# A change to a kernel

A Trainium2 kernel in raw Bass. Each change is traced through the code before it is run; then its result is given, and at the end why.

## The inputs

From the reference program:

~~~python
kernel_name = 'mk_lm_tower_d1_tok_ids512_r4_45e92a'
~~~

The reference program's inputs, by name, type and shape:

~~~text
x: int32 [32, 128]
L0_tok_W: float32 [128, 50257]
L0_tok_b: float32 [128]
L0_attn_W_qkv: float32 [128, 384]
L0_attn_b_qkv: float32 [384]
L0_attn_W_out: float32 [128, 128]
L0_attn_b_out: float32 [128]
L0_attn_decay_logits: float32 [8]
L0_attn_ln_g: float32 [128]
L0_attn_ln_b: float32 [128]
L0_ffn_Wgate: float32 [128, 32]
L0_ffn_bgate: float32 [32]
L0_ffn_Wg: float32 [32, 128, 256]
L0_ffn_bg: float32 [32, 256]
L0_ffn_Wu: float32 [32, 128, 256]
L0_ffn_bu: float32 [32, 256]
L0_ffn_Wd: float32 [32, 256, 128]
L0_ffn_bd: float32 [32, 128]
~~~

## The kernel

This version passes the check below. Parts that the changes do not touch are left out, as marked.

~~~python
from contextlib import ExitStack
import concourse.bass as bass
from concourse import mybir
F32 = mybir.dt.float32
BF16 = mybir.dt.bfloat16
I32 = mybir.dt.int32
U32 = mybir.dt.uint32
ALU = mybir.AluOpType
ACT = mybir.ActivationFunctionType
AXX = mybir.AxisListType.X
NOT_EQUAL = ALU.not_equal
P = 128
SEQS = 32
D = 128
HEADS = 8
HD = D // HEADS
E = 32
FF = 256
TOP = 2
TOK = SEQS * P
U = 2
UNITS = SEQS // U
W = U * P
REG = TOK + P
TILES = TOP * TOK // P + E
ROW = D + 2
DUMMY = E * REG
SKIP = 1 << 20
LN_EPS = 1e-5
DEN_EPS = 1e-6
EMB_SCALE = float(D) ** 0.5
ROW_TOKB, ROW_BV, ROW_BOUT, ROW_LNG, ROW_LNB, ROW_BGATE = (D * i for i in range(6))
ROWS_N = 5 * D + E
PADS = 16
BIAS_N = 2 * FF + D
def build(nc, ids, wt, rows, bqk, decay, wqkv, wout, wgate, wgu, wd, ebias, out):
    ctx = ExitStack()
    with ctx:
        def sb(name, shape, dt=F32):
            return ctx.enter_context(nc.sbuf_tensor(name, shape, dt))
        def ps(name, shape, dt=F32):
            return ctx.enter_context(nc.psum_tensor(name, shape, dt))
        def sem(name):
            return ctx.enter_context(nc.semaphore(name))
        xs_dram = nc.dram_tensor("dispatched_rows", [E * REG + P, ROW], F32, kind="Internal").ap()
        y_dram = nc.dram_tensor("expert_rows", [TOP * TOK, D], F32, kind="Internal").ap()
        wgu_sb = sb("wgu_sb", [P, E * 2 * FF])
        wd_sb = sb("wd_sb", [P, E * 2 * D])
        wqkv_sb = sb("wqkv_sb", [P, 3 * D])
        wout_sb = sb("wout_sb", [P, D])
        wgate_sb = sb("wgate_sb", [P, E])
        rows_sb = sb("rows_sb", [P, ROWS_N])
        bqk_sb = sb("bqk_sb", [P, 2])
        dl_sb = sb("dl_sb", [P, 1])
        lam = sb("lam", [P, 2])
# ... lines 56 to 79 left out
        nm2 = sb("nm2", [P, U])
# ... lines 81 to 85 left out
        xn = sb("xn", [P, U, D])
        xnT = sb("xnT", [P, W])
        relu_qk = sb("relu_qk", [P, 2, W])
        exp_qk = sb("exp_qk", [P, 2, W])
        qk = sb("qk", [P, 2, W])
        kd = sb("kd", [P, 2, W])
        qz = sb("qz", [P, U, 4, 2, P])
# ... lines 93 to 101 left out
        aon = sb("aon", [P, U, D])
        hlb = sb("hlb", [P, U, D])
        st2 = sb("st2", [P, U, 6])
        mv2 = sb("mv2", [P, U, 2])
        ln2 = sb("ln2", [P, U])
        rs2 = sb("rs2", [P, U])
        aog = sb("aog", [P, U, D])
        st3 = sb("st3", [P, U, 6])
        mv3 = sb("mv3", [P, U, 2])
        ln3 = sb("ln3", [P, U])
        rs3 = sb("rs3", [P, U])
        rr = sb("rr", [P, 2, TOP, U, ROW])
        x2T = sb("x2T", [P, W])
        lg = sb("lg", [P, U, E])
        mx = sb("mx", [P, U, 8])
# ... lines 117 to 153 left out
        R = 8
# ... lines 155 to 161 left out
        CB = 4
# ... lines 163 to 165 left out
        sc_ps = bank[0:4]
        xnT_ps = bank[4][:, 0:W]
        v_ps = bank[4][:, W:2 * W]
        qk_ps = bank[5]
        nd_ps = bank[6][:, 0:U * HEADS * (HD + 1)].rearrange("p (a f) -> p a f", f=HD + 1)
        oT_ps = bank[6][:, 0:W]
        ao_ps = bank[6][:, W:2 * W]
        x2T_ps = bank[7][:, 0:W]
        lg_ps = bank[7][:, W:W + U * E]
        rk_ps = bank[7][:, W + U * E:W + 2 * U * E]
# ... lines 176 to 196 left out
        nm2_ready = sem("nm2_ready")
        nm3_ready = sem("nm3_ready")
        kd_ready = sem("kd_ready")
        qd_ready = sem("qd_ready")
        qeo_ready = sem("qeo_ready")
        qz_ready = sem("qz_ready")
# ... lines 203 to 205 left out
        aon_ready = sem("aon_ready")
# ... lines 207 to 210 left out
        xn_ready = sem("xn_ready")
        xnT_made = sem("xnT_made")
        xnT_ready = sem("xnT_ready")
        qk_made = sem("qk_made")
        v_made = sem("v_made")
        act_qk = sem("act_qk")
        qk_ready = sem("qk_ready")
        v_ready = sem("v_ready")
        sc_made = sem("sc_made")
# ... lines 220 to 222 left out
        oT_ready = sem("oT_ready")
        ao_made = sem("ao_made")
        st2_ready = sem("st2_ready")
        mv2_ready = sem("mv2_ready")
        ln2_ready = sem("ln2_ready")
        rs2_ready = sem("rs2_ready")
        aog_ready = sem("aog_ready")
        h2_ready = sem("h2_ready")
        st3_ready = sem("st3_ready")
        mv3_ready = sem("mv3_ready")
        ln3_ready = sem("ln3_ready")
        rs3_ready = sem("rs3_ready")
        rr0_ready = sem("rr0_ready")
        rr1_ready = [sem(f"rr1_ready{b}") for b in range(2)]
        x2T_made = sem("x2T_made")
        x2T_ready = sem("x2T_ready")
        lg_made = sem("lg_made")
        lg_ready = sem("lg_ready")
# ... lines 241 to 281 left out
        CONST_POOL = 20
        TAB_STEPS = 23
        block = ctx.enter_context(nc.Block())
        def lap(t, q):
            return t + (q // R + 1)
        def stands_first(eng, passed):
            eng.wait_ge(passed, 1)
        def steps(eng, step, first, last):
            n = (last - first) // 2
            if n > 1:
                with eng.Fori(0, n) as t:
                    for k in range(2):
                        step(t * 2 + (first + k), (first + k) % 2)
            else:
                n = 0
            for i in range(first + 2 * n, last):
                step(i, i % 2)
        def skewed(eng, step):
            step(-1, 1, True, False, False, False, False)
            step(0, 0, True, True, False, False, False)
            step(1, 1, True, True, True, False, False)
            step(2, 0, True, True, True, True, False)
            step(3, 1, True, True, True, True, True)
            steps(eng, lambda i, b: step(i, b, True, True, True, True, True), 4, UNITS - 1)
            step(UNITS - 1, (UNITS - 1) % 2, False, True, True, True, True)
            step(UNITS, UNITS % 2, False, False, True, True, True)
            step(UNITS + 1, (UNITS + 1) % 2, False, False, False, True, True)
            step(UNITS + 2, UNITS % 2, False, False, False, False, True)
        @block.sync
        def _(sp):
            sp.dma_start(ids_sb[:], ids).then_inc(ids_in, 16)
            sp.dma_start(rows_sb[:], rows.rearrange("(a n) -> a n", a=1).broadcast_to([P, ROWS_N])).then_inc(small_in, 16)
            sp.dma_start(bqk_sb[:], bqk).then_inc(small_in, 16)
            sp.dma_start(dl_sb[:], decay).then_inc(small_in, 16)
            sp.dma_start(wqkv_sb[:], wqkv).then_inc(small_in, 16)
            sp.dma_start(wout_sb[:], wout).then_inc(small_in, 16)
            sp.dma_start(wgate_sb[:], wgate).then_inc(small_in, 16)
# ... lines 319 to 331 left out
            def load_tiles(t, reused):
                _, first_rows = nc.values_load_multi_w_load_instructions(tab_b[0:1, bass.ds(t * R, R)], engines=(mybir.EngineType.SP,),
                                                  min_val=0, max_val=DUMMY,
                                                  skip_runtime_bounds_check_because="VectorE keeps them in 0 .. DUMMY")
                for r, row in enumerate(first_rows):
                    if reused:
                        sp.wait_ge(xT_made, t * R + (r + 1 - R))
                        sp.wait_ge(widx_ready, t * R + (r + 1 - R))
                    sp.dma_start(xs[:, r, :], xs_dram[bass.ds(row, P), :]).then_inc(xs_in[r], 16)
# ... lines 341 to 352 left out
        def _(pool):
            n = [0]
            def made(ins):
                n[0] += 1
                ins.then_inc(pool_const, 1)
# ... lines 358 to 385 left out
            def gather(u, b, staged, count):
                pool.tensor_copy(ids_now[:, b, :], ids_sb[:, bass.ds(u * U, U)]).then_inc(staged, 1)
                stands_first(pool, pool_const)
                pool.wait_ge(staged, count)
                for s in range(U):
                    pool.indirect_dma_start(emb[:, b, s, :], None, wt,
                                            bass.IndirectOffsetOnAxis(ap=ids_now[:, b, s:s + 1], axis=0))\
                        .then_inc(emb_in[b][s], 16)
            def add_b(b, arrived):
                for s in range(U):
                    pool.wait_ge(emb_in[b][s], 16 * arrived)
                pool.tensor_tensor(emb[:, b, :, :], emb[:, b, :, :],
                                   rows_sb[:, None, ROW_TOKB:ROW_TOKB + D].broadcast_to([P, U, D]), ALU.add).then_inc(emb_sum, 1)
            def add_lnb(i, b):
                pool.wait_ge(h_ready, i)
                if not isinstance(i, int) or i >= 2:
                    pool.wait_ge(h2_ready, i - 1)
                pool.tensor_tensor(hlb[:], h[:, b, :, :],
                                   rows_sb[:, None, ROW_LNB:ROW_LNB + D].broadcast_to([P, U, D]), ALU.add).then_inc(hlb_ready, 1)
            def scatter(b, count):
                stands_first(pool, pool_const)
                pool.wait_ge(slot_ready[b], count)
                pool.wait_ge(w_ready[b], count)
                pool.wait_ge(rr1_ready[b], count)
                for k in range(TOP):
                    for s in range(U):
                        pool.indirect_dma_start(xs_dram, bass.IndirectOffsetOnAxis(ap=slot[:, b, k, s:s + 1], axis=0),
                                                rr[:, b, k, s, :], None).then_inc(rows_out[b][k * U + s], 16)
            def gather_static(u):
                if u <= 4:
                    gather(u, u % 2, ids_staged_first, u + 1)
                else:
                    gather(u, u % 2, ids_staged[u % 2], (u - 3) // 2)
            def step(i):
                if i + 1 < UNITS:
                    add_b((i + 1) % 2, (i + 1) // 2 + 1)
                if 1 <= i <= UNITS:
                    add_lnb(i, (i - 1) % 2)
                if i + 2 < UNITS:
                    pool.wait_ge(h_ready, i + 1)
                    gather_static(i + 2)
                if i >= 3:
                    scatter((i - 3) % 2, (i - 3) // 2 + 1)
# ... lines 429 to 453 left out
                                        pad_rows[:].rearrange("p a d -> p (a d)"), None).then_inc(pads_out, 16)
            with pool.Fori(1, TILES // R + 1) as t:
                for r in range(R):
                    stands_first(pool, pool_const)
                    pool.wait_ge(y_ready[r], t)
                    pool.indirect_dma_start(y_dram, bass.IndirectOffsetOnAxis(ap=widx[:, r, 1:2].bitcast(U32), axis=0),
                                            ysb[:, r, :], None, bounds_check=TOP * TOK - 1, oob_is_err=False)\
                        .then_inc(y_out[r], 16)
        @block.scalar
        def _(act):
            nc.scalar.preload_act_table_set("natural_log_exp_and_others")
            act.wait_ge(small_in, 16 * 6)
            nc.scalar.activation(lam[:, 0:1], dl_sb[:], ACT.Exp, scale=-1.0).then_inc(act_const, 1)
            act.wait_ge(dve_const, 1)
            def rstd(var, ln, rs, mv_ready, ln_ready, rs_ready, u):
                act.wait_ge(mv_ready, u + 1)
                nc.scalar.activation(ln[:], var[:, :, 1], ACT.Ln, bias=eps_ln[:, 0:1]).then_inc(ln_ready, 1)
                act.wait_ge(ln_ready, u + 1)
                nc.scalar.activation(rs[:], ln[:], ACT.Exp, scale=-0.5).then_inc(rs_ready, 1)
            def make_h(u, b):
                act.wait_ge(emb_sum, u + 1)
                if later(u, 2):
                    act.wait_ge(hlb_ready, u - 1)
                nc.scalar.activation(h[:, b, :, :], emb[:, b, :, :], ACT.Copy, scale=EMB_SCALE).then_inc(h_ready, 1)
            def later(i, k):
                return not isinstance(i, int) or i >= k
            def step(i, b, norm, first, second, third, fourth):
                c = 1 - b
                if third:
                    rstd(mv2, ln2, rs2, mv2_ready, ln2_ready, rs2_ready, i - 2)
                    act.wait_ge(nm2_ready, i - 1)
                    if later(i, 3):
                        act.wait_ge(aog_ready, i - 2)
                    for s in range(U):
                        ins = nc.scalar.activation(aon[:, s, :], ao_ps[:, s * D:(s + 1) * D], ACT.Identity,
                                                   bias=nm2[:, s:s + 1], scale=rs2[:, s:s + 1])
                    ins.then_inc(aon_ready, 1)
                    rstd(mv3, ln3, rs3, mv3_ready, ln3_ready, rs3_ready, i - 2)
                if norm:
                    make_h(i + 1, c)
                if first:
                    act.wait_ge(qk_made, i + 1)
                    if later(i, 1):
                        act.wait_ge(qk_ready, i)
                    for q in range(2):
                        nc.scalar.activation(relu_qk[:, q, :], qk_ps[:, q * W:(q + 1) * W], ACT.Relu,
                                             bias=bqk_sb[:, q:q + 1]).then_inc(act_qk, 1)
                        nc.scalar.activation(exp_qk[:, q, :], qk_ps[:, q * W:(q + 1) * W], ACT.Exp,
                                             bias=bqk_sb[:, q:q + 1]).then_inc(act_qk, 1)
                if third:
                    act.wait_ge(nm3_ready, i - 1)
                    if later(i, 4):
                        for q in range(TOP * U):
                            if b == 0:
                                act.wait_ge(rows_out[b][q], 8 * i - 16)
                            else:
                                act.wait_ge(rows_out[b][q], 8 * i - 24)
                    for s in range(U):
                        ins = nc.scalar.activation(rr[:, b, 0, s, 0:D],
                                                   h2[:, bass.ds(i * U + (s - 2 * U), 1), :].rearrange("p a d -> p (a d)"),
                                                   ACT.Identity, bias=nm3[:, s:s + 1], scale=rs3[:, s:s + 1])
                    ins.then_inc(rr0_ready, 1)
                if norm:
                    rstd(mv1, ln1, rs1, mv1_ready, ln1_ready, rs1_ready, i + 1)
                if first:
                    act.wait_ge(v_made, i + 1)
                    if later(i, 2):
                        act.wait_ge(nd_made, i - 1)
                    for s in range(U):
                        ins = nc.scalar.activation(vx[:, b, s, :, 0:HD],
                                                   v_ps[:, s * D:(s + 1) * D].rearrange("p (a f) -> p a f", f=HD), ACT.Copy)
                    ins.then_inc(v_ready, 1)
                if norm:
                    act.wait_ge(nm1_ready, i + 2)
                    if later(i, 0):
                        act.wait_ge(xnT_made, i + 1)
                    for s in range(U):
                        ins = nc.scalar.activation(xn[:, s, :], h[:, c, s, :], ACT.Identity, bias=nm1[:, s:s + 1],
                                                   scale=rs1[:, s:s + 1])
                    ins.then_inc(xn_ready, 1)
                if first:
                    act.wait_ge(qd_ready, i + 1)
                    if later(i, 1):
                        act.wait_ge(sc_made, 4 * i)
                    for g in range(3, 4):
                        rows_g = slice(32 * g, 32 * g + 32)
                        for q in range(2):
                            ins = nc.scalar.activation(qz[rows_g, :, g, q, :], qd[rows_g, :].rearrange("p (s l) -> p s l", l=P),
                                                       ACT.Copy, scale=par[rows_g, q:q + 1])
                    ins.then_inc(qeo_ready, 1)
                if third:
                    act.wait_ge(x2T_made, i - 1)
                    nc.scalar.activation(x2T[:], x2T_ps, ACT.Copy).then_inc(x2T_ready, 1)
                if norm:
                    act.wait_ge(xnT_made, i + 2)
                    nc.scalar.activation(xnT[:], xnT_ps, ACT.Copy).then_inc(xnT_ready, 1)
                if third:
                    act.wait_ge(rr0_ready, i - 1)
                    nc.scalar.activation(rr[:, b, 1, :, 0:D], rr[:, b, 0, :, 0:D], ACT.Copy).then_inc(rr1_ready[b], 1)
                if second:
                    act.wait_ge(oT_made, i)
                    nc.scalar.activation(oT[:], oT_ps, ACT.Copy).then_inc(oT_ready, 1)
                if third:
                    act.wait_ge(ls_ready, 2 * i - 2)
                    nc.scalar.activation(es[:], ls[:], ACT.Exp).then_inc(es_ready, 1)
            skewed(act, step)
            nc.scalar.preload_act_table(ACT.Silu)
            def evac_xT(j, r):
                act.wait_ge(xT_made, j + 1)
                if not isinstance(j, int) or j >= R:
                    act.wait_ge(gu_made, j - (R - 1))
                nc.scalar.activation(xT[:, r % R, :], xT_ps[r % 2], ACT.Copy).then_inc(xT_ready, 1)
            def silu(j, r):
                act.wait_ge(gu_made, j + 1)
                if not isinstance(j, int) or j >= 2:
                    act.wait_ge(hh_ready, j - 1)
                nc.scalar.activation(sg[:, r % 2, :], gu_ps[r % 2][:, 0:FF], ACT.Silu).then_inc(sg_ready, 1)
            evac_xT(0, 0)
            with act.Fori(0, TILES // R - 1) as t:
                for r in range(R):
                    evac_xT_j = t * R + (r + 1)
                    act.wait_ge(xT_made, evac_xT_j + 1)
                    nc.scalar.activation(xT[:, (r + 1) % R, :], xT_ps[(r + 1) % 2], ACT.Copy).then_inc(xT_ready, 1)
                    act.wait_ge(gu_made, t * R + (r + 1))
                    nc.scalar.activation(sg[:, r % 2, :], gu_ps[r % 2][:, 0:FF], ACT.Silu).then_inc(sg_ready, 1)
# ... lines 579 to 587 left out
        def _(dve):
            V = nc.vector
            n = [0]
            def link(ins):
                n[0] += 1
                ins.then_inc(dve_const, 1)
                dve.wait_ge(dve_const, n[0])
# ... lines 595 to 604 left out
            link(V.reciprocal(lam[:, 1:2], lam[:, 0:1]))
            link(V.tensor_scalar(lam[:, 0:1], lam[:, 1:2], 0.01, 0.99, ALU.mult, ALU.add))
            for c in range(7):
                m = 1 << c
# ... lines 609 to 614 left out
            link(V.tensor_copy(par[:, 1:2], par_i[:]))
            link(V.tensor_scalar(par[:, 0:1], par[:, 1:2], -1.0, 1.0, ALU.mult, ALU.add))
            link(V.tensor_scalar_mul(decq[:], decq[:], 1.0 / float(HD) ** 0.5))
            for q in range(2):
# ... lines 619 to 626 left out
            link(V.tensor_tensor(eb3[q, :], eb3[q, :], ebm[q, :], ALU.subtract))
            link(V.tensor_copy(bias_bf[64:96, :], eb3[64:96, :]))
            V.tensor_copy(sel[:], selp[:, :, None].broadcast_to([P, E, P])).then_inc(bias_ready, 1)
            link(V.tensor_scalar(pad_i[:, 0:1], rowno[:], 2, None, ALU.logical_shift_right))
            link(V.tensor_scalar(pad_i[:, 1:2], rowno[:], 3, None, ALU.bitwise_and))
            link(V.tensor_copy(pad_e[:], pad_i[:, 0:1]))
            link(V.tensor_copy(pad_q[:], pad_i[:, 1:2]))
            link(V.tensor_scalar(padsel[:], iota_e[:], pad_e[:, 0:1], None, ALU.is_equal))
            link(V.tensor_scalar(padq[:], padq[:], pad_q[:, 0:1], None, ALU.add))
            lng = rows_sb[:, None, ROW_LNG:ROW_LNG + D].broadcast_to([P, U, D])
            bgate = rows_sb[:, None, ROW_BGATE:ROW_BGATE + E].broadcast_to([P, U, E])
            def stats(src, st, mv, st_ready, mv_ready, u):
                for s in range(U):
                    ins = V.bn_stats(st[:, s, :], src(s))
                ins.then_inc(st_ready, 1)
                stands_first(dve, bias_ready)
                dve.wait_ge(st_ready, u)
                for s in range(U):
                    ins = V.bn_aggr(mv[:, s, :], st[:, s, :])
                ins.then_inc(mv_ready, 1)
            def later(i, k):
                return not isinstance(i, int) or i >= k
            def negmean(nm, mv, rs, rs_ready, nm_ready, u):
                dve.wait_ge(rs_ready, u)
                V.scalar_tensor_tensor(out=nm[:], in0=mv[:, :, 0], scalar=-1.0, in1=rs[:], op0=ALU.mult,
                                       op1=ALU.mult).then_inc(nm_ready, 1)
            def step(i, b, norm, first, second, third, fourth):
                c = 1 - b
                if third:
                    negmean(nm2, mv2, rs2, rs2_ready, nm2_ready, i - 1)
                if second:
                    mask(0, i - 1)
                if third:
                    dve.wait_ge(aon_ready, i - 1)
                    V.tensor_tensor(aog[:], aon[:], lng, ALU.mult).then_inc(aog_ready, 1)
                    dve.wait_ge(aog_ready, i - 1)
                    dve.wait_ge(hlb_ready, i - 1)
                    V.tensor_tensor(h2[:, bass.ds(i * U - 2 * U, U), :], aog[:], hlb[:], ALU.add).then_inc(h2_ready, 1)
                if second:
                    mask(1, i - 1)
                if third:
                    stands_first(dve, bias_ready)
                    dve.wait_ge(h2_ready, i - 1)
                    stats(lambda s: h2[:, bass.ds(i * U + (s - 2 * U), 1), :].rearrange("p a d -> p (a d)"),
                          st3, mv3, st3_ready, mv3_ready, i - 1)
                if second:
                    mask(2, i - 1)
                if third:
                    negmean(nm3, mv3, rs3, rs3_ready, nm3_ready, i - 1)
                if norm:
                    dve.wait_ge(h_ready, i + 2)
                    stats(lambda s: h[:, c, s, :], st1, mv1, st1_ready, mv1_ready, i + 2)
                if second:
                    mask(3, i - 1)
                if fourth:
                    dve.wait_ge(es_ready, i - 2)
                    V.tensor_reduce(ssum[:], es[:, :, 0:E], AXX, ALU.add).then_inc(ssum_ready, 1)
                    dve.wait_ge(rr0_ready, i - 2)
                    V.tensor_copy(rr[:, c, :, :, D + 1].bitcast(I32), tokid[:, :, bass.ds(i * U - 3 * U, U)])
                    dve.wait_ge(rk_made, i - 2)
                    V.tensor_tensor(rank[:], rk_ps.rearrange("p (s e) -> p s e", e=E),
                                    eoff[:, None, :].broadcast_to([P, U, E]), ALU.add).then_inc(rank_ready, 1)
                if first:
                    dve.wait_ge(act_qk, 4 * i + 4)
                    V.scalar_tensor_tensor(out=qk[:], in0=exp_qk[:], scalar=1.0, in1=relu_qk[:],
                                           op0=ALU.min, op1=ALU.add).then_inc(qk_ready, 1)
                if fourth:
                    dve.wait_ge(ssum_ready, i - 2)
                    V.reciprocal(rsum[:], ssum[:]).then_inc(rsum_ready, 1)
                if norm:
                    negmean(nm1, mv1, rs1, rs1_ready, nm1_ready, i + 2)
                if first:
                    dve.wait_ge(qk_ready, i + 1)
                    if later(i, 1):
                        dve.wait_ge(qeo_ready, i)
                    hi = slice(96, P)
                    V.tensor_tensor(qd[hi, :].rearrange("p (s l) -> p s l", l=P),
                                    qk[hi, 0, :].rearrange("p (s l) -> p s l", l=P),
                                    decq[hi, None, :].broadcast_to([32, U, P]), ALU.mult).then_inc(qd_ready, 1)
                    if later(i, 1):
                        dve.wait_ge(sc_made, 4 * i)
                    query(0)
                if second:
                    dve.wait_ge(nd_made, i)
                    V.tensor_scalar_add(den[:], nd_ps[:, :, HD], DEN_EPS).then_inc(den_ready, 1)
                    dve.wait_ge(den_ready, i)
                    V.reciprocal(rec[:], den[:]).then_inc(rec_ready, 1)
                    dve.wait_ge(rec_ready, i)
                    V.tensor_tensor(o[:].rearrange("p s (a f) -> p (s a) f", f=HD), nd_ps[:, :, 0:HD],
                                    rec[:, :, None].broadcast_to([P, U * HEADS, HD]), ALU.mult).then_inc(o_ready, 1)
                if first:
                    query(1)
                    query(2)
                    V.tensor_tensor(kd[:, b, :].rearrange("p (s l) -> p s l", l=P),
                                    qk[:, 1, :].rearrange("p (s l) -> p s l", l=P),
                                    deck[:, None, :].broadcast_to([P, U, P]), ALU.mult).then_inc(kd_ready, 1)
                if fourth:
                    dve.wait_ge(rsum_ready, i - 2)
                    V.tensor_tensor(rr[:, c, :, :, D].rearrange("p k s -> p s k"), es[:, :, E:E + TOP],
                                    rsum[:, :, None].broadcast_to([P, U, TOP]), ALU.mult).then_inc(w_ready[c], 1)
                    V.tensor_tensor(mpair[:], msum[:, 0, :], msum[:, 1, :], ALU.add).then_inc(mpair_ready, 1)
                    dve.wait_ge(rank_ready, i - 2)
                    for k in range(TOP):
                        V.tensor_tensor(slotp[:, k, :, :], rank[:], mk[:, k, :, :], ALU.mult).then_inc(slotp_ready, 1)
                    dve.wait_ge(mpair_ready, i - 2)
                    V.tensor_tensor(cum[:, c, :], cum[:, b, :], mpair[:], ALU.add).then_inc(cum_ready, 1)
                    dve.wait_ge(slotp_ready, 2 * i - 4)
                    V.tensor_reduce(slotf[:], slotp[:], AXX, ALU.add).then_inc(slotf_ready, 1)
                if fourth:
                    dve.wait_ge(slotf_ready, i - 2)
                    V.tensor_copy(slot[:, c, :, :], slotf[:]).then_inc(slot_ready[c], 1)
                if third:
                    dve.wait_ge(lg_made, i - 1)
                    V.tensor_tensor(lg[:], lg_ps.rearrange("p (s e) -> p s e", e=E), bgate, ALU.add).then_inc(lg_ready, 1)
                    stands_first(dve, bias_ready)
                    dve.wait_ge(lg_ready, i - 1)
                    for s in range(U):
                        V.max(mx[:, s, :], lg[:, s, :]).then_inc(mx_ready, 1)
                    dve.wait_ge(mx_ready, 2 * i - 2)
                    m1 = mx[:, :, 0:1]
                    V.tensor_tensor(ls[:, :, 0:E], lg[:], m1.broadcast_to([P, U, E]), ALU.subtract).then_inc(ls_ready, 1)
                    V.tensor_tensor(ls[:, :, E:E + TOP], mx[:, :, 0:TOP], m1.broadcast_to([P, U, TOP]),
                                    ALU.subtract).then_inc(ls_ready, 1)
                    for s in range(U):
                        V.max_index(mi[:, s, :], mx[:, s, :], lg[:, s, :]).then_inc(mi_ready, 1)
                    dve.wait_ge(mi_ready, 2 * i - 2)
                    V.tensor_copy(mif[:], mi[:, :, 0:TOP]).then_inc(mif_ready, 1)
                    dve.wait_ge(mif_ready, i - 1)
                    for k in range(TOP):
                        V.tensor_tensor(mk[:, k, :, :], iota_e[:, None, :].broadcast_to([P, U, E]),
                                        mif[:, :, k:k + 1].broadcast_to([P, U, E]), ALU.is_equal).then_inc(mk_ready, 1)
                    dve.wait_ge(mk_ready, 2 * i - 2)
                    V.tensor_tensor(msum[:], mk[:, 0, :, :], mk[:, 1, :, :], ALU.add).then_inc(msum_ready, 1)
                if second:
                    dve.wait_ge(ao_made, i)
                    stats(lambda s: ao_ps[:, s * D:(s + 1) * D], st2, mv2, st2_ready, mv2_ready, i)
            def query(g):
                rows_g = slice(32 * g, 32 * g + 32)
                V.tensor_tensor(qz[rows_g, :, g, :, :],
                                qk[rows_g, 0, :].rearrange("p (s q l) -> p s q l", q=1, l=P).broadcast_to([32, U, 2, P]),
                                decqm[rows_g, None, :, :].broadcast_to([32, U, 2, P]), ALU.mult).then_inc(qz_ready, 1)
            def mask(g, u):
                dve.wait_ge(sc_made, u * 4 + (g + 1))
                if later(u, 1):
                    dve.wait_ge(nd_made, u)
                V.tensor_tensor(sm[:, g, :, :], sc_ps[g][:].rearrange("p (a l) -> p a l", l=P),
                                causal[:, None, :].broadcast_to([P, 2 * U, P]), ALU.mult).then_inc(sm_ready, 1)
            skewed(dve, step)
            k = [0]
            def tstep(ins):
                k[0] += 1
                ins.then_inc(tab_step, 1)
                dve.wait_ge(tab_step, k[0])
            dve.wait_ge(cnt_made, 1)
            tstep(V.tensor_copy(cnt[:], cnt_ps))
            tstep(V.tensor_tensor(padrow_f[:], cnt[:], eoff[:], ALU.add))
            tstep(V.tensor_tensor(padrow_f[:], padrow_f[:], padsel[:], ALU.mult))
            tstep(V.tensor_reduce(padbase[:], padrow_f[:], AXX, ALU.add))
            V.tensor_scalar(padidx[:], padq[:], padbase[:, 0:1], None, ALU.add).then_inc(padidx_ready, 1)
            tstep(V.tensor_scalar_add(padblk[:], padbase[:], float(PADS - 1)))
            tstep(V.tensor_copy(padblk_i[:], padblk[:]))
            tstep(V.tensor_scalar(padblk_i[:], padblk_i[:], 4, None, ALU.logical_shift_right))
            tstep(V.tensor_copy(padblk[:], padblk_i[:]))
            V.tensor_scalar(padbidx[:], padq[:, 0:2], padblk[:, 0:1], None, ALU.add).then_inc(padidx_ready, 1)
            tstep(V.tensor_scalar_add(cnt[:], cnt[:], float(P - 1)))
            tstep(V.tensor_copy(cnt_i[:], cnt[:]))
            tstep(V.tensor_scalar(nt_i[:], cnt_i[:], 7, None, ALU.logical_shift_right))
            tstep(V.tensor_copy(ntf[:], nt_i[:]))
            tstep(V.tensor_tensor_scan(endt[:], onesf[:], ntf[:], 0.0, ALU.mult, ALU.add))
            tstep(V.tensor_scalar(passed[:], endt[:], tileno[:, 0:1], None, ALU.is_le))
            tstep(V.tensor_tensor(passn[:], passed[:], ntf[:], ALU.mult))
            tstep(V.tensor_reduce(tab[:, 0:1], passed[:], AXX, ALU.add))
            tstep(V.tensor_reduce(tab[:, 1:2], passn[:], AXX, ALU.add))
            tstep(V.tensor_tensor(tab[:, 1:2], tileno[:], tab[:, 1:2], ALU.subtract))
            tstep(V.tensor_scalar_mul(tab[:, 2:3], tab[:, 0:1], float(REG)))
            tstep(V.tensor_scalar_mul(tab[:, 1:2], tab[:, 1:2], float(P)))
            tstep(V.tensor_tensor(tab[:, 1:2], tab[:, 1:2], tab[:, 2:3], ALU.add))
            tstep(V.tensor_scalar_min(tab[:, 1:2], tab[:, 1:2], float(DUMMY)))
            tstep(V.tensor_scalar_min(tab[:, 0:1], tab[:, 0:1], float(E - 1)))
# ... lines 806 to 809 left out
            def copy_widx(t, r):
                j = t * R + r
                dve.wait_ge(xs_in[r % R], lap(t, r) * 16)
                if later(j, R):
                    dve.wait_ge(y_out[r % R], lap(t, r) * 16 - 16)
                V.tensor_copy(widx[:, r % R, :], xs[:, r % R, D:D + 2]).then_inc(widx_ready, 1)
            def gate(t, r):
                j = t * R + r
                dve.wait_ge(sg_ready, j + 1)
                if later(j, 2):
                    dve.wait_ge(hT_made, j - 1)
                V.tensor_tensor(hh[:, r % 2, :], gu_ps[r % 2][:, FF:2 * FF], sg[:, r % 2, :], ALU.mult).then_inc(hh_ready, 1)
            def evac_hT(t, r):
                j = t * R + r
                dve.wait_ge(hT_made, j + 1)
                if later(j, 2):
                    dve.wait_ge(y_made, j - 1)
                V.tensor_copy(hT[:, r % 2, :], hT_ps[r % 2]).then_inc(hT_ready, 1)
            def evac_y(t, r):
                j = t * R + r
                dve.wait_ge(y_made, j + 1)
                V.tensor_scalar(ysb[:, r % R, :], y_ps[r % 2], widx[:, r % R, 0:1], None, ALU.mult).then_inc(y_ready[r % R], 1)
            def estep(t, r, full):
                if full or r + 1 < TILES:
                    copy_widx(t, r + 1)
                if full or r < TILES:
                    gate(t, r)
                if full or 0 <= r - 1 < TILES:
                    evac_hT(t, r - 1)
                if full or 0 <= r - 2 < TILES:
                    evac_y(t, r - 2)
# ... lines 841 to 848 left out
            for c in range(SEQS // CB):
                q = slice(c * CB, (c + 1) * CB)
                dve.wait_ge(ya_in[c], 16)
                dve.wait_ge(yb_in[c], 16)
                V.tensor_tensor(ya[:, q, :], ya[:, q, :], h2[:, q, :], ALU.add).then_inc(sum1_ready, 1)
                dve.wait_ge(sum1_ready, c + 1)
                V.tensor_tensor(yb[:, q, :], ya[:, q, :], yb[:, q, :], ALU.add).then_inc(sum_ready, 1)
        @block.tensor
        def _(pe):
            M = nc.tensor.matmul
            def later(i, k):
                return not isinstance(i, int) or i >= k
            pe.wait_ge(small_in, 16 * 6)
            pe.wait_ge(pool_const, CONST_POOL)
            pe.wait_ge(bias_ready, 1)
            def step(i, b, norm, first, second, third, fourth):
                c = 1 - b
                if second:
                    pe.wait_ge(kd_ready, i)
                    pe.wait_ge(qz_ready, 3 * i)
                    pe.wait_ge(qeo_ready, i)
                    if later(i, 2):
                        pe.wait_ge(sm_ready, 4 * i - 4)
                    for g in range(4):
                        for s in range(U):
                            ins = M(sc_ps[g][:, s * 2 * P:(s + 1) * 2 * P], kd[:, c, s * P:(s + 1) * P],
                                    qz[:, s, g, :, :].rearrange("p q l -> p (q l)"), start=True, stop=True)
                        ins.then_inc(sc_made, 1)
                if first:
                    pe.wait_ge(xnT_ready, i + 1)
                    if later(i, 1):
                        pe.wait_ge(act_qk, 4 * i)
                    M(qk_ps[:, 0:W], wqkv_sb[:, 0:D], xnT[:], start=True, stop=True)
                    M(qk_ps[:, W:2 * W], wqkv_sb[:, D:2 * D], xnT[:], start=True, stop=True).then_inc(qk_made, 1)
                    for s in range(U):
                        M(v_ps[:, s * D:(s + 1) * D], xnT[:, s * P:(s + 1) * P], wqkv_sb[:, 2 * D:3 * D],
                          start=True, stop=False)
                        ins = M(v_ps[:, s * D:(s + 1) * D], ones_bf[0:96, :], bias_bf[0:96, BIAS_N:BIAS_N + D],
                                start=False, stop=True)
                    ins.then_inc(v_made, 1)
                if fourth:
                    pe.wait_ge(msum_ready, i - 2)
                    pe.wait_ge(lg_ready, i - 2)
                    if later(i, 4):
                        pe.wait_ge(cum_ready, i - 3)
                    M(rk_ps, tri[:], msum[:].rearrange("p s e -> p (s e)"), start=True, stop=False)
                    M(rk_ps.rearrange("p (s e) -> p s e", e=E), ones_bf[:], cum[:, b:b + 1, :].broadcast_to([P, U, E]), start=False, stop=False)
                    M(rk_ps[:, E:2 * E], ones_bf[:], msum[:, 0, :], start=False, stop=True).then_inc(rk_made, 1)
                if second:
                    pe.wait_ge(v_ready, i)
                    if later(i, 2):
                        pe.wait_ge(aon_ready, i - 1)
                    for g in range(4):
                        pe.wait_ge(sm_ready, 4 * i + (g - 3))
                        for s in range(U):
                            for q in range(2):
                                ins = M(nd_ps[:, s * HEADS + 2 * g + q, :], sm[:, g, 2 * s + q, :],
                                        vx[:, c, s, 2 * g + q, :], start=True, stop=True)
                    ins.then_inc(nd_made, 1)
                if third:
                    pe.wait_ge(rr0_ready, i - 1)
                    if later(i, 3):
                        pe.wait_ge(rank_ready, i - 2)
                    for s in range(U):
                        ins = nc.tensor.transpose(x2T_ps[:, s * P:(s + 1) * P], rr[:, b, 0, s, 0:D], ident[:])
                    ins.then_inc(x2T_made, 1)
                if norm:
                    pe.wait_ge(xn_ready, i + 2)
                    if later(i, 0):
                        pe.wait_ge(v_ready, i + 1)
                    for s in range(U):
                        ins = nc.tensor.transpose(xnT_ps[:, s * P:(s + 1) * P], xn[:, s, :], ident[:])
                    ins.then_inc(xnT_made, 1)
                if third:
                    pe.wait_ge(x2T_ready, i - 1)
                    for s in range(U):
                        ins = M(lg_ps[:, s * E:(s + 1) * E], x2T[:, s * P:(s + 1) * P], wgate_sb[:], start=True, stop=True)
                    ins.then_inc(lg_made, 1)
                if second:
                    pe.wait_ge(o_ready, i)
                    for s in range(U):
                        ins = nc.tensor.transpose(oT_ps[:, s * P:(s + 1) * P], o[:, s, :], ident[:])
                    ins.then_inc(oT_made, 1)
                    pe.wait_ge(oT_ready, i)
                    for s in range(U):
                        M(ao_ps[:, s * D:(s + 1) * D], oT[:, s * P:(s + 1) * P], wout_sb[:], start=True, stop=False)
                        ins = M(ao_ps[:, s * D:(s + 1) * D], ones_bf[0:96, :], bias_bf[0:96, BIAS_N + D:BIAS_N + 2 * D],
                                start=False, stop=True)
                    ins.then_inc(ao_made, 1)
            skewed(pe, step)
            pe.wait_ge(cum_ready, UNITS)
            pe.wait_ge(rank_ready, UNITS)
            M(cnt_ps, ones_bf[:], cum[:, (UNITS + 1) % 2, :], start=True, stop=True).then_inc(cnt_made, 1)
            pe.wait_ge(tab_step, TAB_STEPS)
            for q in range(2):
                ins = M(tab_ps[0:1, q * P:(q + 1) * P], tab[:, q:q + 1], ident[:], start=True, stop=True)
            ins.then_inc(tab_made, 1)
            pe.wait_ge(tab_ready, 2)
            pe.wait_ge(experts_in, 16 * 12)
            def trans_x(t, r):
                j = t * R + r
                pe.wait_ge(xs_in[r % R], lap(t, r) * 16)
                if later(j, 2):
                    pe.wait_ge(xT_ready, j - 1)
                nc.tensor.transpose(xT_ps[r % 2], xs[:, r % R, 0:D], ident[:]).then_inc(xT_made, 1)
            def experts(t):
                _, values = nc.values_load_multi_w_load_instructions(tab_e[0:1, bass.ds(t * R, R + 2)], engines=(mybir.EngineType.PE,),
                                              min_val=0, max_val=E - 1,
                                              skip_runtime_bounds_check_because="VectorE keeps them in 0 .. E - 1")
                return {k - 2: v for k, v in enumerate(values)}
            def gate_up(t, r, e):
                j = t * R + r
                pe.wait_ge(xT_ready, j + 1)
                if later(j, 2):
                    pe.wait_ge(hh_ready, j - 1)
                M(gu_ps[r % 2][:], xT[:, r % R, :], wgu_sb[:, bass.ds(e * (2 * FF), 2 * FF)], start=True, stop=False)
                M(gu_ps[r % 2][:], sel[:, bass.ds(e, 1), :].rearrange("p a t -> p (a t)"), bias_bf[:, 0:2 * FF],
                  start=False, stop=True).then_inc(gu_made, 1)
            def trans_h(t, r):
                j = t * R + r
                pe.wait_ge(hh_ready, j + 1)
                if later(j, 2):
                    pe.wait_ge(hT_ready, j - 1)
                for q in range(2):
                    ins = nc.tensor.transpose(hT_ps[r % 2][:, q * P:(q + 1) * P], hh[:, r % 2, q * P:(q + 1) * P], ident[:])
                ins.then_inc(hT_made, 1)
            def down(t, r, e):
                j = t * R + r
                pe.wait_ge(hT_ready, j + 1)
                if later(j, 2):
                    pe.wait_ge(y_ready[(r - 2) % R], lap(t, r - 2))
                for q in range(2):
                    M(y_ps[r % 2], hT[:, r % 2, q * P:(q + 1) * P], wd_sb[:, bass.ds(e * (2 * D) + q * D, D)],
                      start=(q == 0), stop=False)
                M(y_ps[r % 2], sel[:, bass.ds(e, 1), :].rearrange("p a t -> p (a t)"), bias_bf[:, 2 * FF:BIAS_N],
                  start=False, stop=True).then_inc(y_made, 1)
            def estep(t, r, full, e):
                if full or r + 1 < TILES:
                    trans_x(t, r + 1)
                if full or r < TILES:
                    gate_up(t, r, e[r])
                if full or 0 <= r - 1 < TILES:
                    trans_h(t, r - 1)
                if full or 0 <= r - 2 < TILES:
                    down(t, r - 2, e[r - 2])
# ... lines 994 to 1004 left out
def kernel(**inputs):
# ... lines 1006 to 1029 left out
    args = [nc.dram_tensor(k, v.shape, mybir.dt.from_np(v.dtype), kind="ExternalInput").ap() for k, v in arrays.items()]
    args.append(nc.dram_tensor("out", (TOK, D), F32, kind="ExternalOutput").ap())
# ... lines 1032 to 1035 left out
~~~

## The check

Each version is built for the chip and then run in the instruction-level simulator with its race detector on. The run must end, and the outputs must be finite and agree with the reference within bounds. A version can fail by a data race, a semaphore race, a deadlock, NaN or inf, wrong values, a read of memory that it has not written, or a refusal by the build. The simulator fills memory that was never written with NaN and refuses most reads of bytes that still belong to an earlier tile.

## Change 1, to the kernel above

~~~diff
--- before.py
+++ after.py
@@ -479,18 +479,6 @@
                 return not isinstance(i, int) or i >= k
             def step(i, b, norm, first, second, third, fourth):
                 c = 1 - b
-                if third:
-                    rstd(mv2, ln2, rs2, mv2_ready, ln2_ready, rs2_ready, i - 2)
-                    act.wait_ge(nm2_ready, i - 1)
-                    if later(i, 3):
-                        act.wait_ge(aog_ready, i - 2)
-                    for s in range(U):
-                        ins = nc.scalar.activation(aon[:, s, :], ao_ps[:, s * D:(s + 1) * D], ACT.Identity,
-                                                   bias=nm2[:, s:s + 1], scale=rs2[:, s:s + 1])
-                    ins.then_inc(aon_ready, 1)
-                    rstd(mv3, ln3, rs3, mv3_ready, ln3_ready, rs3_ready, i - 2)
-                if norm:
-                    make_h(i + 1, c)
                 if first:
                     act.wait_ge(qk_made, i + 1)
                     if later(i, 1):
@@ -500,6 +488,18 @@
                                              bias=bqk_sb[:, q:q + 1]).then_inc(act_qk, 1)
                         nc.scalar.activation(exp_qk[:, q, :], qk_ps[:, q * W:(q + 1) * W], ACT.Exp,
                                              bias=bqk_sb[:, q:q + 1]).then_inc(act_qk, 1)
+                if third:
+                    rstd(mv2, ln2, rs2, mv2_ready, ln2_ready, rs2_ready, i - 2)
+                    act.wait_ge(nm2_ready, i - 1)
+                    if later(i, 3):
+                        act.wait_ge(aog_ready, i - 2)
+                    for s in range(U):
+                        ins = nc.scalar.activation(aon[:, s, :], ao_ps[:, s * D:(s + 1) * D], ACT.Identity,
+                                                   bias=nm2[:, s:s + 1], scale=rs2[:, s:s + 1])
+                    ins.then_inc(aon_ready, 1)
+                    rstd(mv3, ln3, rs3, mv3_ready, ln3_ready, rs3_ready, i - 2)
+                if norm:
+                    make_h(i + 1, c)
                 if third:
                     act.wait_ge(nm3_ready, i - 1)
                     if later(i, 4):
@@ -531,6 +531,12 @@
                         ins = nc.scalar.activation(xn[:, s, :], h[:, c, s, :], ACT.Identity, bias=nm1[:, s:s + 1],
                                                    scale=rs1[:, s:s + 1])
                     ins.then_inc(xn_ready, 1)
+                if third:
+                    act.wait_ge(x2T_made, i - 1)
+                    nc.scalar.activation(x2T[:], x2T_ps, ACT.Copy).then_inc(x2T_ready, 1)
+                if norm:
+                    act.wait_ge(xnT_made, i + 2)
+                    nc.scalar.activation(xnT[:], xnT_ps, ACT.Copy).then_inc(xnT_ready, 1)
                 if first:
                     act.wait_ge(qd_ready, i + 1)
                     if later(i, 1):
@@ -541,12 +547,6 @@
                             ins = nc.scalar.activation(qz[rows_g, :, g, q, :], qd[rows_g, :].rearrange("p (s l) -> p s l", l=P),
                                                        ACT.Copy, scale=par[rows_g, q:q + 1])
                     ins.then_inc(qeo_ready, 1)
-                if third:
-                    act.wait_ge(x2T_made, i - 1)
-                    nc.scalar.activation(x2T[:], x2T_ps, ACT.Copy).then_inc(x2T_ready, 1)
-                if norm:
-                    act.wait_ge(xnT_made, i + 2)
-                    nc.scalar.activation(xnT[:], xnT_ps, ACT.Copy).then_inc(xnT_ready, 1)
                 if third:
                     act.wait_ge(rr0_ready, i - 1)
                     nc.scalar.activation(rr[:, b, 1, :, 0:D], rr[:, b, 0, :, 0:D], ACT.Copy).then_inc(rr1_ready[b], 1)
@@ -652,6 +652,10 @@
                                        op1=ALU.mult).then_inc(nm_ready, 1)
             def step(i, b, norm, first, second, third, fourth):
                 c = 1 - b
+                if first:
+                    dve.wait_ge(act_qk, 4 * i + 4)
+                    V.scalar_tensor_tensor(out=qk[:], in0=exp_qk[:], scalar=1.0, in1=relu_qk[:],
+                                           op0=ALU.min, op1=ALU.add).then_inc(qk_ready, 1)
                 if third:
                     negmean(nm2, mv2, rs2, rs2_ready, nm2_ready, i - 1)
                 if second:
@@ -686,10 +690,6 @@
                     dve.wait_ge(rk_made, i - 2)
                     V.tensor_tensor(rank[:], rk_ps.rearrange("p (s e) -> p s e", e=E),
                                     eoff[:, None, :].broadcast_to([P, U, E]), ALU.add).then_inc(rank_ready, 1)
-                if first:
-                    dve.wait_ge(act_qk, 4 * i + 4)
-                    V.scalar_tensor_tensor(out=qk[:], in0=exp_qk[:], scalar=1.0, in1=relu_qk[:],
-                                           op0=ALU.min, op1=ALU.add).then_inc(qk_ready, 1)
                 if fourth:
                     dve.wait_ge(ssum_ready, i - 2)
                     V.reciprocal(rsum[:], ssum[:]).then_inc(rsum_ready, 1)
@@ -749,6 +749,10 @@
                                     ALU.subtract).then_inc(ls_ready, 1)
                     for s in range(U):
                         V.max_index(mi[:, s, :], mx[:, s, :], lg[:, s, :]).then_inc(mi_ready, 1)
+                if second:
+                    dve.wait_ge(ao_made, i)
+                    stats(lambda s: ao_ps[:, s * D:(s + 1) * D], st2, mv2, st2_ready, mv2_ready, i)
+                if third:
                     dve.wait_ge(mi_ready, 2 * i - 2)
                     V.tensor_copy(mif[:], mi[:, :, 0:TOP]).then_inc(mif_ready, 1)
                     dve.wait_ge(mif_ready, i - 1)
@@ -757,9 +761,6 @@
                                         mif[:, :, k:k + 1].broadcast_to([P, U, E]), ALU.is_equal).then_inc(mk_ready, 1)
                     dve.wait_ge(mk_ready, 2 * i - 2)
                     V.tensor_tensor(msum[:], mk[:, 0, :, :], mk[:, 1, :, :], ALU.add).then_inc(msum_ready, 1)
-                if second:
-                    dve.wait_ge(ao_made, i)
-                    stats(lambda s: ao_ps[:, s * D:(s + 1) * D], st2, mv2, st2_ready, mv2_ready, i)
             def query(g):
                 rows_g = slice(32 * g, 32 * g + 32)
                 V.tensor_tensor(qz[rows_g, :, g, :, :],
@@ -876,10 +877,6 @@
                         ins.then_inc(sc_made, 1)
                 if first:
                     pe.wait_ge(xnT_ready, i + 1)
-                    if later(i, 1):
-                        pe.wait_ge(act_qk, 4 * i)
-                    M(qk_ps[:, 0:W], wqkv_sb[:, 0:D], xnT[:], start=True, stop=True)
-                    M(qk_ps[:, W:2 * W], wqkv_sb[:, D:2 * D], xnT[:], start=True, stop=True).then_inc(qk_made, 1)
                     for s in range(U):
                         M(v_ps[:, s * D:(s + 1) * D], xnT[:, s * P:(s + 1) * P], wqkv_sb[:, 2 * D:3 * D],
                           start=True, stop=False)
@@ -929,6 +926,13 @@
                     for s in range(U):
                         ins = nc.tensor.transpose(oT_ps[:, s * P:(s + 1) * P], o[:, s, :], ident[:])
                     ins.then_inc(oT_made, 1)
+                if norm:
+                    pe.wait_ge(xnT_ready, i + 2)
+                    if later(i, 0):
+                        pe.wait_ge(act_qk, 4 * i + 4)
+                    M(qk_ps[:, 0:W], wqkv_sb[:, 0:D], xnT[:], start=True, stop=True)
+                    M(qk_ps[:, W:2 * W], wqkv_sb[:, D:2 * D], xnT[:], start=True, stop=True).then_inc(qk_made, 1)
+                if second:
                     pe.wait_ge(oT_ready, i)
                     for s in range(U):
                         M(ao_ps[:, s * D:(s + 1) * D], oT[:, s * P:(s + 1) * P], wout_sb[:], start=True, stop=False)
~~~

### Trace

1. Hunks in order.
 - ACT: the `third` block (rstd mv2, `aon`, rstd mv3) and `make_h` move below the relu/exp of `qk_ps` (bank 5).
 - ACT: `x2T` and `xnT` evacuations move above the group-3 `qz` writes.
 - DVE: the `qk` combine moves to the top of the step.
 - DVE: the `st2` stats on `ao_ps` (bank 6) move between `max_index` and the `mif` copy.
 - PE: the two `qk_ps` matmuls leave `first` of step i and run under `norm` for unit i+1, after the oT transposes, with waits `xnT_ready, i + 2` and `act_qk, 4 * i + 4`.

2. Do the PE counts match? Step -1 waits `xnT_ready` 1, skips `act_qk`, and gives `qk_made` 1. ACT step 0 wants 1. Step 0 waits `xnT_ready` 2 and `act_qk` 4 and gives 2. Step 5 waits 7 and 24, where 24 is ACT step 5. The last `norm` step is 14, giving `qk_made` 16; ACT step 15 wants 16. The counts match, one producer per semaphore.

3. Can the early matmul overwrite live bank 5? Unit i's relu/exp are the four increments to 4i+4, and these are waited for. Closed.

4. `xnT` now lives longer: qk of unit i+1 reads it in step i, v of that unit in step i+1 after `pe.wait_ge(xnT_ready, i + 1)`. ACT overwrites it in step i+1 only after `xnT_made` i+3. Those transposes are issued after both readers, and matmuls complete in program order. In bank 4, transposes still wait `v_ready, i + 1`, and v still waits for the `xnT` evacuation. No access is exposed.

5. Is there a cycle around the top of step i? DVE waits `act_qk` 4i+4. ACT step i first waits `qk_made` i+1 and `qk_ready` i. The former is PE step i-1, needing `o_ready` i-1 from DVE step i-1, `xnT_ready` i+1 from ACT step i-1 and `act_qk` 4i, also ACT step i-1. None lies in step i of DVE or ACT. For i=1: PE step 0 has no oT and needs `xnT_ready` 2 and `act_qk` 4. No cycle.

6. ACT step i now waits `xnT_made` i+2 before `qeo_ready` i+1. PE reaches those transposes after sc (`qeo_ready` i, previous ACT step), nd (DVE masks of step i) and x2T (`rr0_ready` i-1, earlier in ACT step i; `rank_ready`). The masks precede DVE's need for `qeo_ready` i, also old. Consistent.

7. DVE stats wait `ao_made` i before `msum`. PE ao needs `oT_ready` i. ACT's oT copy follows qeo, which needs `qd_ready` i+1, earlier in DVE step i. PE rk in step i wants `msum_ready` i-2, from DVE step i-1. ACT's `es` wait is after oT, with `ls` already issued. In step 15 `norm` is false and ao follows oT directly. No deadlock.

8. Moved `third` on ACT: `aon` still waits `nm2_ready` and `aog_ready`. `make_h` keeps `emb_sum` and `hlb_ready, u - 1`; the latter needs `h2_ready` i-1, made after this step's `aon`, which remains ahead of `make_h`. DVE's h2 is behind the top combine, whose input ACT has already issued. Bank 6: nd waits `aon_ready` i-1, and ao waits `oT_ready`. Ordered.

9. Does the early combine overwrite `qk` under its readers? `qd`, `query` and `kd` read it on DVE. Formerly `mask(0)` waited `sc_made`, which implied `kd_ready` and `qz_ready`. From step 1 on, the stats at the end wait on `st_ready` from a DVE instruction after `kd`, so those reads are finished. Between steps 0 and 1 nothing follows `kd`: step 0 has no `second`, `third` or `fourth`. The step 1 combine waits `act_qk` 8, which implies `qd_ready` 1 through ACT's qeo but not `kd_ready` 1. Only DVE's queue orders the `kd` read before the `qk` write. The Trainium skill's page on VectorE calls a same-engine read-after-write unsafe, and describes the queue as strict FIFO; it does not list a write after an earlier read as a fault. The later write streams behind the earlier reads. This leaves residual doubt about the detector only.

10. Are `exp_qk`/`relu_qk` safe? ACT waits `qk_ready, i` before rewriting. `mi` is untouched by stats and `mi_ready` 2i-2 is still waited before `mif`. `mv2` and `st2` are rewritten after `ao_made` i, which follows nd's `aon_ready` wait, thus after `nm2`. No new shape or operand appears; the growth in space is zero.

11. Weighing: counts, banks and cycles close. The riskiest access is the `qk` write at step 1 after `kd` of step 0, held by in-order execution on one engine; the new PE write into bank 5 is held by `pe.wait_ge(act_qk, 4 * i + 4)`. The forecast is a pass, with a data race as the alternative.

Verdict before the run: it passes the check (chance of passing: 77 in 100).

### Result

The version failed with a data race.

~~~text
RaceCondition: Single-core race (core 0)
WRITE(qk) without proper synchronization with prior op READ(qk) which is DVE instruction #59, but this WRITE is only synchronized with DVE instructions through #58.
Prior Instruction I-1449 : DVE TensorTensor out=[dt.float32@qz_set:[[2048, 32], [1024, 2], [1, 256]]] in=[dt.float32@qk_set:[[512, 32], [128, 2], [0, 2], [1, 128]], dt.float32@decqm_set:[[256, 32], [0, 2], [1, 256]]] op=AluOpType.mult  update:S[qz_ready]++1
Current Instruction I-1454 : DVE TensorScalarPtr wait:S[act_qk]>=8 out=[dt.float32@qk_set:[[512, 128], [1, 512]]] in=[dt.float32@exp_qk_set:[[512, 128], [1, 512]], 1, dt.float32@relu_qk_set:[[512, 128], [1, 512]]] op0=AluOpType.min reverse0=False op1=AluOpType.add reverse1=False apply_transpose=False is_tensor_scalar_addr=False is_scalar_tensor_tensor=True is_tensor_tensor_scan=False negate_second_output=False  update:S[qk_ready]++1
~~~

## Trying a fix

Step 9 found it: DVE #59 is a step 0 `query` read of `qk`; the step 1 combine, waiting only `act_qk` 8, is synchronized through #58. The later `kd` read is equally exposed. The moved combine needs `qz_ready` 3*i and `kd_ready` i.

~~~diff
--- before.py
+++ after.py
@@ -654,4 +654,7 @@
                 c = 1 - b
                 if first:
+                    if later(i, 1):
+                        dve.wait_ge(qz_ready, 3 * i)
+                        dve.wait_ge(kd_ready, i)
                     dve.wait_ge(act_qk, 4 * i + 4)
                     V.scalar_tensor_tensor(out=qk[:], in0=exp_qk[:], scalar=1.0, in1=relu_qk[:],
~~~

Before step i the three queries per step have given `qz_ready` 3*i and the `kd` multiply has given `kd_ready` i, so at step 1 the waits for 3 and 1 cover every remaining `qk` reader. Both increments come from earlier DVE instructions that need nothing from step i, so no cycle is added, and the next increments follow the waits. The remaining risk is another lost ordering among the moved blocks, hidden by this first message; none was found in the printed lines. Chance of passing: 88 in 100.

The patched version passed the check.

The pass confirms that the two waits at the combine close the race; the patched version was not run on a chip. The patch cures the fault and keeps all of change 1. The cause overstates in "needs `qz_ready` 3*i and `kd_ready` i": `kd` follows the queries in DVE's queue, so by the message's "through #58" counting the `kd_ready` wait should cover them as well. The `qz_ready` wait then adds no order, though no printed run tested either wait alone.

## Why change 1 failed

The deciding rule comes from the message: the checker accepts a DVE write over earlier DVE reads only if a semaphore wait or an explicit drain covers those reads, and queue order does not count.

In the passing kernel, the `sc_made` wait of `mask(0, i - 1)` and the `st_ready` wait of the `norm` stats both came before step 1's combine.

A chip would probably be unharmed: the Trainium skill's TensorE page calls VectorE's queue strict FIFO, and the stale data measured on its VectorE page is a read after a write. Three more DVE operations separate the named pair.

The trace in hindsight. Step 9 found the gap and kept only "residual doubt about the detector", and step 11 forecast a pass. That inferred an accepted order from the absence of a rule. What the chip tolerates was taken for what the race detector accepts.

The printed kernel has same-engine waits such as `dve.wait_ge(qk_ready, i + 1)`. That one covers a read after a write, so it shows that queue order is not relied on there but does not settle the case of a write after a read. The check also runs a race detector that works from synchronization. Step 11 rightly named this access the riskiest, but repeated the mistake by resting it on in-order execution.

Step 9 also named only `kd` as the exposed reader, while the three `query` reads were equally exposed. It credited the VectorE page with "strict FIFO", wording that stands on the TensorE and PSUM pages. The recounted semaphore values in steps 2 to 8 hold.

To carry over. When a write moves to the top of a software-pipelined step, find for each earlier reader on the same engine the semaphore wait that covers it, in the prologue steps where optional blocks are absent too. If only VectorE's queue order remains, expect this detector to report a race.
